# A change to a kernel

A Trainium2 kernel in raw Bass. Each change is traced through the code before it is run; then its result is given, and at the end why.

## The inputs

From the reference program:

~~~python
kernel_name = 'mk_prb_d2_jaxref_r8_78e25d'
~~~

The reference program's inputs, by name, type and shape:

~~~text
L0_attn_x: float32 [8, 256, 256]
L0_attn_Wq: float32 [256, 256]
L0_attn_Wk: float32 [256, 256]
L0_attn_Wv: float32 [256, 256]
L0_attn_Wo: float32 [256, 256]
L0_ffn_gate_w: float32 [8, 256]
L0_ffn_shared_wg: float32 [352, 256]
L0_ffn_shared_wu: float32 [352, 256]
L0_ffn_shared_wd: float32 [256, 352]
L0_ffn_exp_wg: float32 [8, 176, 256]
L0_ffn_exp_wu: float32 [8, 176, 256]
L0_ffn_exp_wd: float32 [8, 256, 176]
L1_attn_W_d_q: float32 [85, 256]
L1_attn_b_d_q: float32 [85]
L1_attn_q_norm_g: float32 [85]
L1_attn_q_norm_b: float32 [85]
L1_attn_W_u_q: float32 [256, 85]
L1_attn_b_u_q: float32 [256]
L1_attn_W_d_kv: float32 [136, 256]
L1_attn_b_d_kv: float32 [136]
L1_attn_kv_norm_g: float32 [128]
L1_attn_kv_norm_b: float32 [128]
L1_attn_W_u_kv: float32 [384, 128]
L1_attn_b_u_kv: float32 [384]
L1_attn_W_o: float32 [256, 256]
L1_attn_b_o: float32 [256]
L1_ffn_gate_W_packed: int32 [2048, 128]
L1_ffn_gate_scales: float32 [2048, 8]
L1_ffn_up_W_packed: int32 [2048, 128]
L1_ffn_up_scales: float32 [2048, 8]
L1_ffn_down_W_packed: int32 [256, 1024]
L1_ffn_down_scales: float32 [256, 64]
~~~

## The kernel

This version passes the check below. Parts that the changes do not touch are left out, as marked.

~~~python
from contextlib import ExitStack
import concourse.bass as bass
from concourse import mybir
F32 = mybir.dt.float32
F32R = mybir.dt.float32r
BF16 = mybir.dt.bfloat16
F16 = mybir.dt.float16
I32 = mybir.dt.int32
U16 = mybir.dt.uint16
U32 = mybir.dt.uint32
ALU = mybir.AluOpType
ACT = mybir.ActivationFunctionType
AX = mybir.AxisListType
P = 128
D = 256
KD = D // P
BATCHES, SEQ = 8, 256
TOKENS = BATCHES * SEQ
NT = 512
G = TOKENS // NT
# ... lines 21 to 25 left out
HALVES, HG = 2, 2
TT = HG * NT // P
TILES = 23
# ... lines 29 to 34 left out
DENOM = float(D) ** 0.5 / SEQ
MLP = 2048
T1 = MLP // P
H, DH, DN, DR = 16, 16, 8, 8
# ... lines 39 to 41 left out
SLOT = 6 * DH
MASKED = -1e30
Q_SLOTS = ((0, 1, 4), (2, 3), (5,))
K_SLOTS = ((0, 2, 5), (1, 3), (4,))
FILLS = (0, 1, 4, 5, 6, 7, 2, 3, 8, 9, 10, 11)
D_QR = D_Q + DR
C_BK, C_BQ, C_COS, C_SIN = 4, 6, 10, 12
COLS = 14
O_QKV = 3 * KD * D
O_O = 0
O_SG = O_O + KD * D
O_SU = O_SG + KD * SH_FF
O_SD = O_SU + KD * SU_W
O_E = O_SD + T0 * D
W0_COLS = O_E + N_EXP * E_COLS
PIECES0 = [(0, 896), (896, O_SD), (O_SD, O_E)] + [(O_E + e * E_COLS, O_E + (e + 1) * E_COLS) for e in range(N_EXP)]
R_MASK = P
R_DESC = R_MASK + N_EXP * TT
R_START = R_DESC + N_EXP
R_COLS = R_START + 24
ROUTE_STEPS = 31
ROUND = float(2 ** 23 + P - 1)
W4_BLOCK = 6 * 512
W4_LOADS = ((8, 12, 18), (12, 18, 21), (18, 24, 23))
A_DN = 0
A_UQ = A_DN + KD * 256
A_UKV = A_UQ + D
A_O = A_UKV + 2 * D
WA_COLS = A_O + KD * D
# ... lines 71 to 77 stand in the diff
F4_UNIT = 2.0 ** 14
W4_AT = dict(zip((8, 10, 12, 14, 16, 18, 20, 22, 24, 26, 30, 32, 34, 36, 38, 40, 42, 44), range(6, 2 * NQ)))
W4_ORDER = (6, 7, 8, 0, 1, 9, 10, 11, 4, 5, 2, 3)
IN_PLACE = 4
NP = 6
NE = 4
def transformer_blocks(nc, xT, xtok, w0, wa, turn_w, biasc, biasv, cols, spread_c, bo, ones_c, ident_c, identb_c,
                       mask_c, ones_rows, route_c, qs4, x1s, w4s, xs0, xs1, ys0, ys1, out):
    ctx = ExitStack()
    with ctx:
        def sb(name, shape, dt, where=ctx):
            return where.enter_context(nc.sbuf_tensor(name, shape, dt))
        def sem(name):
            return ctx.enter_context(nc.semaphore(name))
        wh = sb("wh", [P, W0_COLS], F32R)
        wl = sb("wl", [P, W0_COLS], F32R)
        ct = ExitStack()
        tok = sb("tok", [P, 3, 4, D], F32, ct)
        lgt0 = sb("lgt0", [P, NT], F32, ct)
        ct.close()
        ah = sb("ah", [P, WA_COLS], F32R)
        al = sb("al", [P, WA_COLS], F32R)
        x = sb("x", [P, 2, KD, NT], F32)
        ones = sb("ones", [P, P], F32)
        epsb = sb("epsb", [P, 1], F32)
        identf = sb("identf", [P, P], F32)
        slot = sb("slot", [P, HALVES, 2, TT], I32)
# ... lines 105 to 113 left out
        yl = sb("yl", [P, KD, SEQ], F32R, cy)
# ... lines 115 to 129 left out
        ce.close()
        ex = sb("ex", [P, 2, NT], F32)
        c0 = ExitStack()
        cl = ExitStack()
        late = sb("late", [P, 2 * O_QKV], F32, cl)
        cl.close()
        wqh = sb("wqh", [P, O_QKV], F32R, c0)
        wql = sb("wql", [P, O_QKV], F32R, c0)
        unit = sb("unit", [P, 1], F32, c0)
        rc = sb("rc", [P, R_COLS], F32, c0)
        bx = sb("bx", [P, 4, 6], F32, c0)
        mvx = sb("mvx", [P, G, 4, 2], F32, c0)
        sdx = sb("sdx", [P, G + 1, 4], F32, c0)
        rsx = sb("rsx", [P, G, 4], F32, c0)
        pick = sb("pick", [P, 2, N_EXP * TT], F32, c0)
        best = sb("best", [P, 2, TT], F32, c0)
        total = sb("total", [P, 2, TT], F32, c0)
        sizes = sb("sizes", [P, N_EXP], F32, c0)
        place_f = sb("place_f", [P, 2, TT], F32, c0)
        xn = sb("xn", [P, 4, D], F32, c0)
        lgt1 = sb("lgt1", [P, NT], F32, c0)
        cv = ExitStack()
        hth = sb("hth", [P, 2, D], F32R, cv)
        htl = sb("htl", [P, 2, D], F32R, cv)
        cv.close()
        vs = sb("vs", [P, 2, NT], F32, c0)
# ... lines 156 to 165 stand in the diff
        c0.close()
        c1 = ctx
        bc = sb("bc", [P, C_W], F32, c1)
        bv = sb("bv", [P, D], F32, c1)
        gb = sb("gb", [P, COLS], F32, c1)
        bqc = sb("bqc", [P, 2, KD], F32, c1)
        bout = sb("bout", [P, KD], F32, c1)
        spreadf = sb("spreadf", [P, P], F32, c1)
        ident = sb("ident", [P, P], BF16, c1)
        maskq = sb("maskq", [P, P], BF16, c1)
        maskk = sb("maskk", [P, P], BF16, c1)
        ys = sb("ys", [P, 8, DH + 1], F32, c1)
        yr = sb("yr", [P, 8], F32, c1)
        bst = sb("bst", [P, 4, 6], F32, c1)
        mv = sb("mv", [P, 4, 2], F32, c1)
        cstd = sb("cstd", [P, 4], F32, c1)
        crs = sb("crs", [P, 4], F32, c1)
        v3 = sb("v3", [P, 2, H, 3, DH + 1], BF16, c1)
        qT = sb("qT", [P, H, SEQ], BF16, c1)
        kT = sb("kT", [P, H, SEQ], BF16, c1)
        mx = sb("mx", [P, 2, H], F32, c1)
        nm = sb("nm", [P, 2, 2, H], BF16, c1)
        mT = sb("mT", [P, SEQ], BF16, c1)
        spread = sb("spread", [P, P], F32R, c1)
        c2 = ExitStack()
        std1 = sb("std1", [P, NT], F32, c2)
        c2.close()
        cth = sb("cth", [P, 2, SEQ], F32R, c1)
        ctl = sb("ctl", [P, 2, SEQ], F32R, c1)
        yh = ctl
        qp = sb("qp", [P, 3, KD, SEQ], BF16, c1)
        kp = sb("kp", [P, 3, KD, SEQ], BF16, c1)
        ph = sb("ph", [P, NP, NT], F16)
# ... lines 199 to 202 left out
        qf = flat(sq)[:, 0:KD * SEQ].rearrange("p (m t) -> p m t", m=KD)
# ... lines 204 to 208 left out
        ring = [ctx.enter_context(nc.psum_tensor(f"ring{i}", [P, NT], F32)) for i in range(4)]
        pm = ctx.enter_context(nc.psum_tensor("pm", [P, NT], F32))
        pv = ctx.enter_context(nc.psum_tensor("pv", [P, NT], F32))
# ... lines 212 to 219 left out
        s_wlo = [sem(f"weights_split{i}") for i in range(2)]
# ... lines 221 to 247 left out
        s_bits, s_sclh, s_scll, s_code, s_w4 = map(
            sem, ("bit_steps", "scales_hi", "scales_split", "codes", "w4_parts"))
# ... lines 250 to 258 left out
        s_s, s_mx, s_nm, s_mtr, s_mT = map(sem, ("score_bank", "score_max", "max_split", "max_turned", "max_in"))
# ... lines 260 to 262 left out
        s_sT, s_e, s_y, s_yst, s_yn = map(
# ... lines 264 to 350 left out
        def staged(n):
            if n < EARLY:
                return stage[:, n % NS, 0:pieces[n][0].shape[1]]
            half = WA_COLS // 2
            return (late[:, 8 * D:8 * D + half], xc[:, :, :].rearrange("p k t -> p (k t)")[:, 0:half],
                    sq[:, :, :].rearrange("p k t -> p (k t)")[:, 0:3 * D])[n - EARLY]
        lo_of = {0: [0, 2, 4, 6, 8, 10, 14], 1: [1, 3, 5, 7, 9, 11, 12, 13]}
        def w0k(off, width, k, a, b):
            return slice(off + k * width + a, off + k * width + b)
# ... lines 360 to 371 left out
        def step_of(unit):
            return 2 * W4_ORDER.index(unit // 2) + unit % 2
        STORES = NQ - IN_PLACE
        def gate_up_at(t, half, k):
            return t // 4 * W4_BLOCK + (KD * half + k) * QW + t % 4 * P
        def second_gate(t):
            return t in (9, 15)
        def down_at(t):
            return t // 4 * W4_BLOCK + (2 * KD + t % 2) * QW + t % 4 // 2 * D
        block = ctx.enter_context(nc.Block())
        @block.sync
        def _(sp):
            def tokens_in(g):
                sp.dma_start(token_rows(g), xtok[:, 4 * g:4 * g + 4, :]).then_inc(s_tok[g], 16)
            def piece(n):
                if NS <= n < EARLY:
                    sp.wait_ge(s_wlo[n % 2], lo_of[n % 2].index(n - NS) + 1)
# ... lines 389 to 402 left out
            def w4_out(k):
                if not in_place(k):
                    sp.wait_ge(s_w4, 2 * (k + 1))
                    sp.dma_start(w4s[:, unit_of(k), :, :], w4hl[:, k % 2, :, :].bitcast(F32)).then_inc(s_w4out[k % 2], 16)
                if k % 2 and k // 2 + 2 < NQ:
                    codes_in(k // 2 + 2)
            def w4_load(c):
# ... lines 410 to 414 left out
                for i, dst in enumerate((wh, wl)):
                    sp.dma_start(dst[:, a * QW:b * QW].rearrange("p (n c) -> p n c", c=QW).bitcast(F32),
# ... lines 417 to 431 left out
            def clear(h):
                rows = xs_d[h].rearrange("(t p) d -> p t d", p=P)
                sp.dma_start(rows, yg[:, 0, :].unsqueeze(1).to_broadcast([P, TILES, D])).then_inc(s_fill[h], 16)
            def small_in(i):
                t, src = ((bc[:, :], biasc.partition_broadcast(P)), (bv[:, :], biasv.partition_broadcast(P)),
                          (gb[:, :], cols), (bout[:, :], bo), (spreadf[:, :], spread_c),
                          (ident[:, :], identb_c.bitcast(BF16)), (maskq[:, :], mask_c[0].bitcast(BF16)),
                          (maskk[:, :], mask_c[1].bitcast(BF16)))[i]
                sp.dma_start(t, src).then_inc(s_const if i else s_bc, 16)
            tokens_in(0)
            piece(0)
            sp.dma_start(identf[:, :], ident_c).then_inc(s_ident, 16)
            piece(1)
            tokens_in(1)
            piece(2)
            piece(3)
            x_in(0)
            piece(4)
            piece(5)
            tokens_in(2)
            tokens_in(3)
            for t, src in ((ones, ones_c), (rc, route_c)):
                sp.dma_start(t[:, :], src).then_inc(s_const, 16)
            x_in(1)
            for n in range(6, 11):
                piece(n)
            x1_out(0)
            piece(11)
            piece(12)
            sp.wait_ge(s_zero, 1)
            clear(0)
# ... lines 463 to 496 stand in the diff
                    x1_out(3)
                if q == 4:
                    sp.wait_ge(s_out, 16 * G)
                    x_in(5)
                if 6 <= q < 14:
                    small_in(q - 6)
                if q == TILES + 21:
                    w4_load(0)
                if 12 <= q < 15:
                    piece(EARLY + q - 12)
            rows_store(HALVES * PAIRS - 2)
            rows_store(HALVES * PAIRS - 1)
            w4_load(1)
            sp.wait_ge(s_ey, HALVES * TILES)
            for done in s_yd:
                sp.wait_ge(done, 16 * PAIRS)
            sp.dma_start(kT[SLOT:SLOT + 2, :, :], ones_rows.bitcast(BF16)).then_inc(s_ones, 16)
            def place(nb):
                for m in range(KD):
                    rows = slice(8 * m, 8 * m + 8)
                    def q_slots(part):
                        for i in Q_SLOTS[part]:
                            sp.dma_start(qT[i * DH:(i + 1) * DH, rows, :], qp[:, part, m, :]).then_inc(s_slot[m], 16)
                    def k_slots(part):
                        for i in K_SLOTS[part]:
                            sp.dma_start(kT[i * DH:(i + 1) * DH, rows, :], kp[:, part, m, :]).then_inc(s_slot[m], 16)
                    if nb:
                        sp.wait_ge(s_sT, 12 * nb - 6 + 6 * m)
# ... lines 525 to 549 left out
        def _(pe):
            def prod(o, lo_hi_w, x_hi, x_lo, first, last):
                w_hi, w_lo = lo_hi_w
                pe.matmul(o, w_hi, x_hi, start=first, stop=False, skip_group_check=True)
                pe.matmul(o, w_lo, x_hi, start=False, stop=False, skip_group_check=True)
                return pe.matmul(o, w_hi, x_lo, start=False, stop=last, skip_group_check=True)
# ... lines 556 to 607 left out
            def counts(h):
# ... lines 609 to 612 left out
                pe.matmul(count_bank(h)[:, 0:n], rc[:, 0:P], rs[:, 0, :], start=True, stop=True, skip_group_check=True)
                pe.matmul(count_bank(h)[:, n:2 * n], ones[:, :], rs[:, 0, :], start=True, stop=True,
                          skip_group_check=True).then_inc(s_pfx, 1)
            def qkv(g, m, j):
                which, bank, done = ((2, (0, 3), s_v), (1, (1, 0), s_k), (0, (2, 1), s_q))[j]
# ... lines 618 to 624 left out
                for k in range(KD):
# ... lines 626 to 628 left out
                    mm = prod(ring[bank[m]][:, :], (wqh[:, s], wql[:, s]), xi[:, k, :], xo[:, k, :], k == 0, k == KD - 1)
                mm.then_inc(done, 1)
            def shared(g, t):
# ... lines 632 to 641 left out
                for o, off, width in ((ring[gate_bank(t)], O_SG, SH_FF), (up_bank(g, t), O_SU, SU_W)):
                    if t == T0 - 1:
                        rows = width - t * P
                    if o is pm:
                        continue
                    for k in range(KD):
                        s = w0k(off, width, k, t * P, t * P + rows)
# ... lines 649 to 684 left out
            def expert_in(q, at):
# ... lines 686 to 690 left out
                for k in range(KD):
                    tok = slice(t * D + k * P, t * D + (k + 1) * P)
                    xi, xo = hh[:, pp % 2, tok], hl[:, pp % 2, tok]
                    cols = bass.ds(at + (O_E + k * 2 * E_FF), 2 * E_FF)
                    pe.matmul(o, xi, wh[:, cols], start=k == 0, stop=False, skip_group_check=True)
                    pe.matmul(o, xi, wl[:, cols], start=False, stop=False, skip_group_check=True)
                    mm = pe.matmul(o, xo, wh[:, cols], start=False, stop=k == KD - 1, skip_group_check=True)
# ... lines 698 to 708 left out
            def expert_out(q, at):
# ... lines 710 to 716 left out
                for c in range(2):
                    tok = slice(c * P, (c + 1) * P)
                    gi, go = hth[0:E_CH, q % 2, tok], htl[0:E_CH, q % 2, tok]
                    cols = bass.ds(at + (O_E + 4 * E_FF + c * D), D)
                    pe.matmul(o, gi, wh[0:E_CH, cols], start=c == 0, stop=False, skip_group_check=True)
                    pe.matmul(o, gi, wl[0:E_CH, cols], start=False, stop=False, skip_group_check=True)
                    mm = pe.matmul(o, go, wh[0:E_CH, cols], start=False, stop=c == 1, skip_group_check=True)
                mm.then_inc(s_ey, 1)
            def latents(nb):
# ... lines 726 to 728 left out
                for t in range(2):
                    tok = slice(hb * SEQ + t * P, hb * SEQ + (t + 1) * P)
                    o = ring[2][:, t * 256:(t + 1) * 256]
                    for k in range(KD):
                        s = w0k(A_DN, 256, k, 0, 256)
                        xx = (xh[:, k, tok], xl[:, k, tok])
                        pe.matmul(o, xx[0], ah[:, s], start=k == 0, stop=False, skip_group_check=True)
                        pe.matmul(o, xx[1], ah[:, s], start=False, stop=False, skip_group_check=True)
                        mm = pe.matmul(o, xx[0], al[:, s], start=False, stop=k == KD - 1, skip_group_check=True)
                mm.then_inc(s_cps, 1)
            pe.wait_ge(s_zero, 1)
            for _ in range(WARM):
                pe.matmul(ring[3][:, :], yg[:, 0, 0:P], yg[:, :, :].rearrange("p a d -> p (a d)"), start=True, stop=True,
                          skip_group_check=True)
            pe.wait_ge(s_ident, 16)
            turn_tokens(0)
            pe.wait_ge(s_wlo[0], 1)
            pe.wait_ge(s_wlo[1], 1)
            qkv(0, 0, 0)
            for g in range(G):
# ... lines 749 to 758 left out
                if g == 0:
                    pe.wait_ge(s_wlo[0], 2)
                    pe.wait_ge(s_wlo[1], 2)
# ... lines 762 to 765 left out
                if g == 0:
                    pe.wait_ge(s_wlo[0], 3)
# ... lines 768 to 773 left out
                if g == G - 1:
                    for i in range(2):
                        pe.wait_ge(s_wlo[i], len([n for n in lo_of[i] if n < EARLY]))
                    turn_rows(0)
                shared_down(g, 2)
            at = [None] * HALVES * TILES
            pe.wait_ge(s_rt, ROUTE_STEPS)
            at[0] = expert_at(0)
            for q in range(HALVES * TILES):
                expert_in(q, at[q])
                if q == HALVES * TILES - 1:
                    for i in range(2):
                        pe.wait_ge(s_wlo[i], len(lo_of[i]))
                    normed(G)
                    latents(0)
                if q + 1 < HALVES * TILES:
                    if q + 1 == TILES:
                        pe.wait_ge(s_rt, ROUTE_STEPS * HALVES)
                    at[q + 1] = expert_at(q + 1)
# ... lines 793 to 806 left out
                if q >= 2:
                    expert_out(q - 2, at[q - 2])
            turn_gated(HALVES * TILES - 1)
            for q in (HALVES * TILES - 2, HALVES * TILES - 1):
                expert_out(q, at[q])
            def turn_latents(nb):
                pe.wait_ge(s_cn, 4 * (nb + 1))
                for t in range(2):
                    pe.transpose(ring[2][0:D_QR, t * P:(t + 1) * P], cn[:, t, 0:D_QR], identf[:, :])
                    mm = pe.transpose(ring[2][:, SEQ + t * P:SEQ + (t + 1) * P], cn[:, t, D_QR:], identf[:, :])
                mm.then_inc(s_ctr, 1)
            def up_q(nb):
                pe.wait_ge(s_ctl, 2 * nb + 2)
                for m in range(KD):
                    s = slice(A_UQ + m * P, A_UQ + (m + 1) * P)
                    mm = prod(ring[2][:, m * SEQ:(m + 1) * SEQ], (ah[0:D_Q, s], al[0:D_Q, s]), cth[0:D_Q, 0, :],
                              ctl[0:D_Q, 0, :], True, True)
                mm.then_inc(s_qkv, 1)
            def up_k(nb):
# ... lines 826 to 828 left out
                for m in range(KD):
                    s = slice(A_UKV + m * P, A_UKV + (m + 1) * P)
                    o = ring[2][:, m * SEQ:(m + 1) * SEQ]
                    for part in (cth, ctl):
                        pe.matmul(o, spread[0:D_QR, :], part[0:D_QR, 0, :], start=part is cth, stop=False,
                                  skip_group_check=True)
                    mm = prod(o, (ah[:, s], al[:, s]), cth[:, 1, :], ctl[:, 1, :], False, True)
                mm.then_inc(s_qkv, 1)
            def up_v(nb):
                pe.wait_ge(s_kr, 2 * nb + 2)
                off = A_UKV + D
                for t in range(2):
                    th, tl = cth[:, 1, t * P:(t + 1) * P], ctl[:, 1, t * P:(t + 1) * P]
                    o = ring[2][:, t * D:(t + 1) * D]
                    pe.matmul(o, th, ah[:, off:off + D], start=True, stop=False, skip_group_check=True)
                    pe.matmul(o, tl, ah[:, off:off + D], start=False, stop=False, skip_group_check=True)
                    mm = pe.matmul(o, th, al[:, off:off + D], start=False, stop=True, skip_group_check=True)
                mm.then_inc(s_qkv, 1)
            def scores(nb, *fills):
                for j in fills:
                    if j % 6 == 0:
                        pe.wait_ge(s_slot[j // 6], SLOTS * (nb + 1))
                    if j == 0:
                        if nb == 0:
                            pe.wait_ge(s_const, 16 * 9)
                            pe.wait_ge(s_prep, SETUP0 + SETUP1)
                        else:
                            pe.wait_ge(s_e, 12 * nb)
                    if j >= 2:
                        pe.wait_ge(s_mx, 12 * nb + j - 1)
                    f = FILLS[j]
                    i = 0 if f < 4 else 1
                    width = (i + 1) * P
# ... lines 862 to 872 stand in the diff
                for i in range(2):
                    mm = pe.transpose(mbank[0:2 * H, i * P:(i + 1) * P],
                                      nm[:, i, :, :].rearrange("p a h -> p (a h)"), ident[:, :])
                mm.then_inc(s_mtr, 1)
            def probs(nb, *fills):
                for f in fills:
                    if f == 0:
                        pe.wait_ge(s_ones, 16)
                        pe.wait_ge(s_md, 32 * (nb + 1))
                        pe.wait_ge(s_mx, 12 * nb + 12)
                    if f >= 2:
                        pe.wait_ge(s_e, 12 * nb + f - 1)
                    hg, part = f // 3, f % 3
                    kt = 0 if part < 2 else 1
                    heads = range(4 * hg + 2 * part, 4 * hg + 2 * part + 2) if kt == 0 else \
                        range(4 * hg, 4 * hg + 4)
# ... lines 889 to 899 stand in the diff
                pe.wait_ge(s_phd, n + 1)
                pe.wait_ge(s_plp, 2 * n + 2)
                pe.wait_ge(s_pld, n + 1)
                if hg == 0:
                    pe.wait_ge(s_mT, nb + 1)
                    pe.wait_ge(s_vsp, 4 * (nb + 1))
                else:
                    pe.wait_ge(s_yst, 2 * n - 1)
                bank = ring[3]
                for i in range(2):
                    for hn in range(4):
                        o = bank[:, (4 * i + hn) * 51:(4 * i + hn + 1) * 51]
                        for kt in range(i + 1):
                            if kt == 0:
                                slot, col = (3 * n + hn // 2) % NP, (hn % 2) * SEQ + i * P
                            else:
                                slot, col = (3 * n + 2) % NP, hn * P
                            vv = v3[:, kt, 4 * hg + hn, :, :].rearrange("p s d -> p (s d)")
                            pe.matmul(o, ph[:, slot, col:col + P], vv, start=kt == 0, stop=False,
                                      skip_group_check=True)
                            mm = pe.matmul(o, pl[:, slot, col:col + P], vv, start=False, stop=kt == i,
                                           skip_group_check=True)
                mm.then_inc(s_y, 1)
            def turn_y(nb):
                pe.wait_ge(s_yn, 4 * nb + 4)
                for m in range(KD):
                    for i in range(2):
                        mm = pe.transpose(ring[3][:, m * SEQ + i * P:m * SEQ + (i + 1) * P],
                                          y[:, i, 8 * m:8 * m + 8, :].rearrange("p h d -> p (h d)"), identf[:, :])
                mm.then_inc(s_ytr, 1)
            def project(nb):
                g, hb = nb // 2, nb % 2
                pe.wait_ge(s_yl, nb + 1)
                for m in range(KD):
                    for k in range(KD):
                        s = w0k(A_O, D, k, m * P, (m + 1) * P)
                        mm = prod(acc[:, m, hb * SEQ:(hb + 1) * SEQ], (ah[:, s], al[:, s]), yh[:, k, :],
                                  yl[:, k, :], False, False)
                mm.then_inc(s_ao, 1)
            def half1(g, t, half):
                bank = pv if half else ring[2] if second_gate(t) else pm
                for k in range(KD):
                    c = gate_up_at(t, half, k)
                    mm = prod(bank[:, :], (wh[:, c:c + P], wl[:, c:c + P]), xh[:, k, :], xl[:, k, :], k == 0,
# ... lines 944 to 1086 left out
        def _(a):
# ... lines 1088 to 1099 left out
            def weights(*which):
                for n in which:
                    a.wait_ge(s_stage[n % NS], 16 * (n // NS + 1))
                    if n == TURNED:
                        a.wait_ge(s_turnw, 3)
                    a.activation(pieces[n][1], staged(n), ACT.Copy).then_inc(s_whi, 1)
            def scales_hi(n):
                a.wait_ge(s_ws[n % 2], 16 * (n // 2 + 1))
                if n >= 2:
                    a.wait_ge(s_w4, 4 * (n - 1))
                a.activation(scl_h[:, n % 2, :], scl(n), ACT.Copy, scale=F4_UNIT).then_inc(s_sclh, 1)
            def activate(n, bank, rows, func):
# ... lines 1112 to 1114 left out
                a.activation(act[0:rows, n % 2, :], bank[0:rows, :], func).then_inc(s_act, 1)
# ... lines 1116 to 1177 left out
            def expert_rows(pp):
                n = pair_tiles(pp)
                a.wait_ge(s_ey, TILES * (pp // PAIRS) + 2 * (pp % PAIRS) + n)
                if 2 <= pp < HALVES * PAIRS - 1:
                    a.wait_ge(s_yd[pp % 2], 16 * (pp // 2))
                bank = (pm, pv)[pp % 2][:, 0:n * D].rearrange("p (t d) -> p t d", t=n)
                a.activation(rows_from(pp), bank, ACT.Copy).then_inc(s_yo, 1)
            a.wait_ge(s_prep, 1)
            a.activation(sdx[:, G, 0:1], epsb[:, :], ACT.Sqrt)
            token_std(0)
            weights(0, 1)
            tokens_hi(0)
            weights(2, 3)
            token_std(1)
            for g in range(G):
                v_scaled(g, 0)
                if g < G - 1:
                    tokens_hi(g + 1)
                v_scaled(g, 1)
                if g == 0:
                    weights(4)
                if g % HG:
                    logit_rows(g)
                vhat_hi(g, 0)
                if g == 1:
                    weights(8, 9)
# ... lines 1204 to 1215 stand in the diff
                    if t:
                        split_h(n - 1, ST_M[t - 1])
                    if g < 2:
                        weights(*(((5,), (6,), (7,)), ((10,), (11,), ()))[g][t])
                    if t == T0 - 1:
                        split_h(n, ST_M[t])
                if g == 0:
                    token_std(2)
# ... lines 1224 to 1232 stand in the diff
                    gated_hi(q - 1)
                if W4_AT.get(q, 1) % 2 == 0:
                    scales_hi(W4_AT[q] // 2)
                if q == 16:
                    a.wait_ge(s_disp[1], 16 * 2 * TT)
                    weights(13)
                if q == 18:
                    weights(14)
                if 8 <= q - TILES < 12:
                    weigh_first(q - TILES - 8)
                if q == TILES + 15:
                    ln_square(G)
                if q == TILES + 18:
                    ln_std(G)
                if q == TILES + 20:
                    ln_hi(G)
                if q >= 2 and pair_done(q - 2) is not None:
                    expert_rows(pair_done(q - 2))
            gated_hi(HALVES * TILES - 1)
            def latents_std(nb):
                a.wait_ge(s_bn, 8 * (nb + 1))
                a.activation(cstd[:, :], mv[:, :, 1], ACT.Sqrt, bias=epsb[:, :]).then_inc(s_cstd, 1)
            expert_rows(HALVES * PAIRS - 2)
            latents_std(0)
            expert_rows(HALVES * PAIRS - 1)
            def affine_latents(nb):
# ... lines 1259 to 1261 left out
                for w, rows in ((0, D_QR), (1, P)):
                    a.activation(ctf[0:rows, w, :], ring[2][0:rows, w * SEQ:(w + 1) * SEQ], ACT.Identity,
# ... lines 1264 to 1267 left out
            def q_first(nb):
# ... lines 1269 to 1274 left out
                for m in range(KD):
                    a.activation(qp[:, 0, m, :], ring[2][:, m * SEQ:(m + 1) * SEQ], ACT.Identity,
# ... lines 1277 to 1280 left out
            def k_first(nb):
                a.wait_ge(s_qkv, 3 * nb + 2)
                for m in range(KD):
                    a.activation(kp[:, 0, m, :], ring[2][:, m * SEQ:(m + 1) * SEQ], ACT.Identity,
# ... lines 1285 to 1288 left out
            def activate1(n):
                a.wait_ge(s_gate, n - T0 * G + 1)
                a.wait_ge(s_hl, n - 1)
                bank = ring[2] if second_gate((n - T0 * G) % T1) else pm
                a.activation(hf[:, n % 2, :], bank[:, :], ACT.Gelu_apprx_tanh).then_inc(s_act, 1)
            def place_max(nb):
                a.wait_ge(s_mtr, nb + 1)
                a.activation(mT[0:2 * H, :], ring[3][:, :].bitcast(BF16)[0:2 * H, 0:SEQ], ACT.Copy).then_inc(s_mT, 1)
                a.wait_ge(s_mT, nb + 1)
                for part in range(2):
                    a.dma_start(qT[SLOT + part:SLOT + part + 1, :, :], mT[part * H:(part + 1) * H, :]).then_inc(s_md, 16)
            def exponentials(nb, f):
                n = 12 * nb + f
                a.wait_ge(s_sT, n + 1)
# ... lines 1303 to 1404 left out
        def _(pool):
# ... lines 1406 to 1411 left out
            def weights(*which):
                for n in which:
                    pool.wait_ge(s_whi, n + 1)
                    low(pieces[n][2], staged(n), pieces[n][1]).then_inc(s_wlo[1], 1)
            def w4_parts(k):
                n = k // 2
                pool.wait_ge(s_code, k + 1)
                pool.wait_ge(s_scll, n + 1)
                at = unit_of(k) * QW
                if in_place(k):
                    pool.wait_ge(s_dn, T0 * G)
                    if at + QW > O_E + E_COLS:
                        pool.wait_ge(s_ey, TILES + 2 * N_EXP)
                    elif at + QW > O_E:
                        pool.wait_ge(s_ey, TILES + N_EXP)
                    hi, lo = wh[:, at:at + QW], wl[:, at:at + QW]
                else:
                    if stored(k):
                        pool.wait_ge(s_w4out[k % 2], 16 * stored(k))
                    hi, lo = w4hl[:, k % 2, 0, :], w4hl[:, k % 2, 1, :]
                w = codes_of(k).bitcast(F16).rearrange("p (n h) -> p n h", h=2)[:, :, 0]
                pool.tensor_tensor(hi, w, scl_h[:, n % 2, :], ALU.mult).then_inc(s_w4, 1)
                pool.tensor_tensor(lo, w, scl(n), ALU.mult).then_inc(s_w4, 1)
            def rows_out_to(h, *tiles):
                pool.wait_ge(s_rt, ROUTE_STEPS * h + 28)
                pool.wait_ge(s_fill[h], 16)
                for i in tiles:
                    for a in range(2):
                        pool.indirect_dma_start(xs_d[h][:, :], bass.IndirectOffsetOnAxis(ap=slot[:, h, a, i:i + 1], axis=0),
                                                tokens(HG * h + i // 4, i % 4), None).then_inc(s_disp[h], 16)
# ... lines 1442 to 1445 left out
                        pool.wait_ge(done, 16 * PAIRS // 2 * (1 if c == 0 else HALVES))
                if c == 0:
                    for done in s_fill:
                        pool.wait_ge(done, 16)
                elif c < 3:
                    pool.wait_ge(s_dn, T0 * G)
                elif c == 3:
                    pool.wait_ge(s_disp[1], 16 * 2 * TT)
                else:
                    pool.wait_ge(s_cbt, c // 4 * 4)
                    if c >= 8:
                        pool.wait_ge(s_plp, 16 * (c // 4 - 1))
                        pool.wait_ge(s_pld, 8 * (c // 4 - 1))
                for a in range(2):
                    pool.indirect_dma_start(back_rows(c)[:, a, :], None, ys_d[h][:, :],
                                            bass.IndirectOffsetOnAxis(ap=slot[:, h, a, i:i + 1], axis=0)).then_inc(
                        s_gat[c % 4], 16)
            pool.memset(yg[:, :, :], 0.0).then_inc(s_zero, 1)
            weights(1, 3)
            split_h(0, ST_M[0])
            weights(5)
            split_h(1, ST_M[1])
            split_h(2, ST_M[2])
            weights(7, 9)
            split_h(3, ST_M[0])
            split_h(4, ST_M[1])
# ... lines 1472 to 1494 stand in the diff
            for k in range(11, 16):
                w4_parts(k)
            for c in range(4):
                rows_back(c)
            w4_parts(16)
            w4_parts(17)
            w4_parts(18)
            w4_parts(19)
            for k in range(20, 23):
                rows_back(k - 16)
                w4_parts(k)
            w4_parts(23)
            pool.wait_ge(s_res, G)
            pool.wait_ge(s_ey, HALVES * TILES)
            pool.memset(v3[:, :, :, :, DH:], 0.0).then_inc(s_prep, 1)
            pool.wait_ge(s_prep, SETUP0 + 1)
            pool.memset(v3[:, :, :, 0, DH:], 1.0).then_inc(s_prep, 1)
            pool.wait_ge(s_prep, SETUP0 + SETUP1)
            def split_values(nb):
                if nb:
                    pool.wait_ge(s_y, 4 * nb)
                pool.wait_ge(s_vb, nb + 1)
                n = 4 * nb
                part = lambda i: v3[:, :, :, i, 0:DH]
                pool.tensor_copy(part(0), vf).then_inc(s_vsp, 1)
                pool.wait_ge(s_vsp, n + 1)
# ... lines 1521 to 1565 left out
        def _(v):
            def sub(dst, src, hi):
                return v.tensor_tensor(dst, src, hi.bitcast(F32), ALU.subtract)
            def ln_centre(n):
# ... lines 1570 to 1573 left out
                mean = ln_bank(n).unsqueeze(1).to_broadcast([P, KD, NT])
# ... lines 1575 to 1580 left out
            def ln_scale(n):
                v.wait_ge(s_rstd, 4 * (n - G + 1))
                v.tensor_tensor(xc[:, :, :], xc[:, :, :], std_of(n)[:, :].unsqueeze(1).to_broadcast([P, KD, NT]),
# ... lines 1584 to 1587 left out
            def weights(*which):
                for n in which:
                    v.wait_ge(s_whi, n + 1)
                    sub(pieces[n][2], staged(n), pieces[n][1]).then_inc(s_wlo[0], 1)
# ... lines 1592 to 1614 left out
            over_e = lambda ap: ap.unsqueeze(2).to_broadcast([P, TT, N_EXP])
            over_i = lambda ap: ap.unsqueeze(2).to_broadcast([P, N_EXP, TT])
            def choose(h, a):
                n = ROUTE_STEPS * h + 6 * a
                desc = rc[:, R_DESC:R_DESC + N_EXP].unsqueeze(1).to_broadcast([P, TT, N_EXP])
# ... lines 1620 to 1639 left out
            def shares(h):
# ... lines 1641 to 1648 left out
                v.scalar_tensor_tensor(out=share[:, h, :, :], in0=best[:, :, :], scalar=ROUTE_SCALE,
                                       in1=total[:, 1:2, :].to_broadcast([P, 2, TT]), op0=ALU.mult,
                                       op1=ALU.mult).then_inc(s_rt, 1)
            def offsets(h):
# ... lines 1653 to 1667 left out
                v.tensor_tensor_scan(end, unit[:, :].to_broadcast([P, N_EXP]), sizes[:, :], 0.0, ALU.mult,
# ... lines 1669 to 1671 left out
            def positions(h):
# ... lines 1673 to 1680 left out
                v.tensor_tensor(rt[:, 1:3, :], pick[:, :, :], rt[:, 3:4, :].to_broadcast([P, 2, n]),
# ... lines 1682 to 1687 left out
            def owners(h):
                r = ROUTE_STEPS * h
                past = rs[0:1, 0:3, :].rearrange("p a b -> p (a b)").rearrange("p (j e) -> p j e", e=N_EXP)
                v.tensor_tensor(past, rc[0:1, R_START:R_START + 24].unsqueeze(2).to_broadcast([1, 24, N_EXP]),
                                filled[0:1, 2:3, :].to_broadcast([1, 24, N_EXP]), ALU.is_ge).then_inc(s_rt, 1)
# ... lines 1693 to 1697 left out
            def attention(g, m):
# ... lines 1699 to 1705 left out
                for b in range(NT // SEQ):
                    cols = slice(b * SEQ, (b + 1) * SEQ)
                    v.tensor_tensor_scan(kvt[:, m, cols], unit[:, :].to_broadcast([P, SEQ]), vfl[:, m, cols], 0.0,
# ... lines 1709 to 1773 left out
            def gated(n, bank, rows):
# ... lines 1775 to 1779 left out
                v.tensor_tensor(hf[0:rows, n % 2, :], act[0:rows, n % 2, :], bank[0:rows, :],
# ... lines 1781 to 1783 left out
            def codes(k):
                code_bits(k)
                code_join(k)
            token_stats(0)
            token_norm(0)
            weights(0)
# ... lines 1790 to 1792 left out
            weights(2)
            v.wait_ge(s_prep, SETUP0)
            for g in range(G):
# ... lines 1796 to 1798 left out
                attention(g, 1)
                vhat_lo(g, 0)
                vhat_lo(g, 1)
                if g == 0:
                    weights(4)
                if g % HG:
                    choose(g // HG, 0)
                for t in range(T0):
                    gated(g * T0 + t, up_bank(g, t), ST_M[t])
                    if g == 0 and t == 0:
                        token_stats(2)
                        token_stats(3)
                    if g == 0 and t == 1:
                        weights(6)
                    if g == 0 and t == 2:
                        token_norm(2)
                        token_norm(3)
                    if g == 1 and t == 0:
                        weights(8)
                    if g == 1 and t == 1:
                        choose(0, 1)
                    if g == 1 and t == 2:
                        shares(0)
                        weights(10)
                        offsets(0)
                        positions(0)
# ... lines 1825 to 1842 stand in the diff
                        owners(1)
                if g in (0, 2):
                    residual(g)
            seg = (slice(0, D_Q), slice(D_QR, D_QR + D_KV))
            def bias_latents(nb):
                v.wait_ge(s_cps, nb + 1)
                if nb == 0:
                    v.wait_ge(s_bc, 16)
                both = lambda ap: ap.unsqueeze(1).to_broadcast([P, 2, ap.shape[1]])
                v.tensor_tensor(c[:, :, :], ring[2][:, :].rearrange("p (t n) -> p t n", t=2)[:, :, 0:C_W], both(bc[:, :]),
                                ALU.add).then_inc(s_c, 1)
            def latent_stats(nb):
                v.wait_ge(s_c, nb + 1)
                for t in range(2):
                    for w in range(2):
                        v.bn_stats(bst[:, 2 * t + w, :], c[:, t, seg[w]]).then_inc(s_bn, 1)
            def latent_spread(nb):
                v.wait_ge(s_bn, 8 * nb + 4)
                for i in range(4):
                    v.bn_aggr(mv[:, i, :], bst[:, i, :]).then_inc(s_bn, 1)
            rows_lo(0)
            residual(G - 1)
            for q in range(HALVES * TILES):
                expert_gated(q)
                if turned_in(q) is not None:
                    rows_lo(turned_in(q))
                if q == HALVES * TILES - 1:
# ... lines 1870 to 1875 stand in the diff
                    turn_weights()
                if q == 18:
                    weights(14)
                if 8 <= q - TILES < 12:
                    weigh_rows(q - TILES - 8)
                if q == TILES + 11:
                    add_rows(0)
                    add_rows(1)
                if q == TILES + 13:
                    add_rows(2)
                    add_rows(3)
                if q == TILES + 15:
                    ln_centre(G)
                if q == TILES + 18:
                    ln_inverse(G, 0, 1)
                if q == TILES + 19:
                    ln_inverse(G, 2, 3)
                if q == TILES + 19:
                    ln_scale(G)
                if q == TILES + 21:
                    ln_lo(G)
            latent_stats(0)
            gated_lo(HALVES * TILES - 1)
            latent_spread(0)
            v.wait_ge(s_res, G)
            def gated1(n):
# ... lines 1902 to 1918 left out
            tiles = lambda bank: bank[:, :].rearrange("p (t n) -> p t n", t=2)
            both = lambda ap: ap.unsqueeze(1).to_broadcast([P, 2, ap.shape[1]])
# ... lines 1921 to 1926 left out
            def q_rest(nb):
                v.wait_ge(s_q0, 2 * nb + 2)
                for m in range(KD):
                    v.scalar_tensor_tensor(out=qf[:, m, :], in0=ring[2][:, m * SEQ:(m + 1) * SEQ],
# ... lines 1931 to 1935 left out
            def k_rest(nb):
                v.wait_ge(s_k0, 2 * nb + 2)
                for m in range(KD):
                    v.scalar_tensor_tensor(out=kf[:, m, :], in0=ring[2][:, m * SEQ:(m + 1) * SEQ],
# ... lines 1940 to 1950 left out
            def maxima(nb, *fills):
                for j in fills:
                    v.wait_ge(s_s, 12 * nb + j + 1)
# ... lines 1954 to 1965 left out
            def normalize(nb, hg):
# ... lines 1967 to 1970 left out
                bank = ring[3][:, 0:8 * 51].rearrange("p (x s d) -> p x d s", x=8, s=3)
                v.tensor_reduce(ys[:, :, :], bank, AX.X, ALU.add).then_inc(s_yst, 1)
# ... lines 1973 to 1975 left out
                v.tensor_tensor(y[:, :, 4 * hg:4 * hg + 4, :],
                                ys[:, :, 0:DH].rearrange("p (i h) d -> p i h d", i=2),
                                yr[:, :].rearrange("p (i h) -> p i h", i=2).unsqueeze(3).to_broadcast([P, 2, 4, DH]),
# ... lines 1979 to 2109 left out
def _layouts(i):
# ... lines 2111 to 2165 left out
    up = lambda w: w[order].T.reshape(P, 4, QW)
    down = a["L1_ffn_down_W_packed"].T[:, perm].reshape(8, P, D).transpose(1, 0, 2).reshape(P, 4, QW)
    by_block = lambda *kinds: np.concatenate([w[:, i:i + 1] for i in range(4) for w in kinds], 1)
    q4 = by_block(up(a["L1_ffn_gate_W_packed"]), up(a["L1_ffn_up_W_packed"]), down)
    ups = lambda w: np.repeat(w[order].T, 16, 0).reshape(P, 4, QW)
    downs = np.repeat(a["L1_ffn_down_scales"].T[:, perm], 16, 0).reshape(8, P, D).transpose(1, 0, 2).reshape(P, 4, QW)
# ... lines 2172 to 2182 left out
    return {
# ... lines 2184 to 2188 left out
        "ones_rows": bf16(np.ones((2, H * SEQ), f)).reshape(2, H, SEQ),
        "qs4": np.stack([q4.astype(np.int32), np.ascontiguousarray(s4, f).view(np.int32)], 2),
    }
def kernel(**inputs):
# ... lines 2193 to 2205 left out
    args["w4s"] = nc.dram_tensor("w4s", (P, 2 * NQ, 2, QW), F32, kind="Internal").ap()
# ... lines 2207 to 2209 left out
    return np.ascontiguousarray(o.transpose(2, 0, 1)).reshape(BATCHES, SEQ, D)
~~~

## The check

Each version is built for the chip and then run in the instruction-level simulator with its race detector on. The run must end, and the outputs must be finite and agree with the reference within bounds. A version can fail by a data race, a semaphore race, a deadlock, NaN or inf, wrong values, a read of memory that it has not written, or a refusal by the build. The simulator fills memory that was never written with NaN and refuses most reads of bytes that still belong to an earlier tile.

## Change 1, to the kernel above

~~~diff
--- before.py
+++ after.py
@@ -71,7 +71,7 @@
 NS = 4
 STAGE = E_COLS
 EARLY, TURN_W = 13, 15
-WARM = 7
+WARM = 5
 FLIGHT = 4
 QW = 512
 NQ = 3 * MLP // QW
@@ -156,10 +156,10 @@
         cs = ExitStack()
         stage = sb("stage", [P, NS, STAGE], F32, cs)
         cs.close()
+        w4hl = sb("w4hl", [P, 2, 2, QW], F32R, c0)
         ws = sb("ws", [P, 2, 2, QW], I32, c0)
         even = sb("even", [P, 2, QW], I32, c0)
         scl_h = sb("scl_h", [P, 2, QW], BF16, c0)
-        w4hl = sb("w4hl", [P, 2, 2, QW], F32R, c0)
         vhh, vhl = hh, hl
         vfl = hf
         kvt = vs
@@ -463,34 +463,33 @@
             sp.wait_ge(s_out, 16)
             x_in(2)
             for i in range(2):
-                sp.wait_ge(s_wlo[i], len([n for n in lo_of[i] if n < EARLY]))
+                sp.wait_ge(s_wlo[i], len([n for n in lo_of[i] if n < EARLY - 1]))
             for n in range(2):
                 codes_in(n)
             x1_out(1)
             sp.wait_ge(s_out, 16 * 2)
             x_in(3)
             clear(1)
-            w4_out(0)
-            w4_out(1)
             x1_out(2)
             sp.wait_ge(s_out, 16 * 3)
             x_in(4)
-            w4_out(2)
-            w4_out(3)
             rows_load(0)
             rows_load(1)
+            w4_out(0)
+            w4_out(1)
             for q in range(HALVES * TILES):
                 if q == 0:
                     rows_load(2)
                     rows_load(3)
+                    w4_out(2)
                     rows_load(4)
                 turned = turned_in(q)
                 if turned is not None and turned + FLIGHT < HALVES * PAIRS:
                     rows_load(turned + FLIGHT)
                 if q >= 3 and pair_done(q - 3) is not None:
                     rows_store(pair_done(q - 3))
-                if q in (6, 7):
-                    w4_out(q - 2)
+                if q in (4, 7, 10):
+                    w4_out(q // 3 + 2)
                 if q - 3 in W4_AT:
                     w4_out(W4_AT[q - 3])
                 if q == 2:
@@ -862,11 +861,13 @@
                     heads = range(4 * f, 4 * f + 4) if i == 0 else range(2 * (f - 4), 2 * (f - 4) + 2)
                     for n, h in enumerate(heads):
                         o = ring[j % 2][:, n * width:(n + 1) * width]
-                        pe.matmul(o, qT[0:SLOT, h, i * P:(i + 1) * P], kT[0:SLOT, h, 0:width], start=True, stop=False,
+                        pe.matmul(o, qT[0:SLOT, h, i * P:(i + 1) * P], kT[0:SLOT, h, 0:width], start=n == 0, stop=False,
                                   skip_group_check=True)
-                        mm = pe.matmul(o[:, i * P:(i + 1) * P], ident[:, :], maskq[:, :], start=False, stop=True,
-                                       skip_group_check=True)
-                    mm.then_inc(s_s, 1)
+                    on_diagonal(ring[j % 2], len(heads), i * P, maskq).then_inc(s_s, 1)
+            def on_diagonal(bank, heads, at, mask):
+                blocks = bank[:, :].rearrange("p (n w) -> p n w", n=heads)[:, :, at:at + P]
+                return pe.matmul(blocks, ident[:, :], mask[:, :].unsqueeze(1).to_broadcast([P, heads, P]), start=False,
+                                 stop=True, skip_group_check=True)
             def turn_max(nb):
                 pe.wait_ge(s_nm, 2 * nb + 2)
                 mbank = ring[3][:, :].bitcast(BF16)
@@ -889,11 +890,9 @@
                     width = SEQ - kt * P
                     for n, h in enumerate(heads):
                         o = ring[f % 2][:, n * width:(n + 1) * width]
-                        pe.matmul(o, kT[0:SLOT + 2, h, kt * P:(kt + 1) * P], qT[0:SLOT + 2, h, kt * P:SEQ], start=True,
+                        pe.matmul(o, kT[0:SLOT + 2, h, kt * P:(kt + 1) * P], qT[0:SLOT + 2, h, kt * P:SEQ], start=n == 0,
                                   stop=False, skip_group_check=True)
-                        mm = pe.matmul(o[:, 0:P], ident[:, :], maskk[:, :], start=False, stop=True,
-                                       skip_group_check=True)
-                    mm.then_inc(s_sT, 1)
+                    on_diagonal(ring[f % 2], len(heads), 0, maskk).then_inc(s_sT, 1)
             def values(nb, hg):
                 n = 4 * nb + hg
                 pe.wait_ge(s_pha, 2 * n + 2)
@@ -1204,12 +1203,8 @@
                 if g % HG:
                     scores_of(g // HG)
                 vhat_hi(g, 1)
-                if g == G - 1:
-                    scales_hi(2)
                 for t in range(T0):
                     n = g * T0 + t
-                    if g == 2 and t:
-                        scales_hi(t - 1)
                     if t == T0 - 1 and g % HG == 0:
                         logit_rows(g)
                     activate(n, ring[gate_bank(t)], ST_M[t], ACT.Silu)
@@ -1224,9 +1219,14 @@
                     token_std(3)
                 if g == 1:
                     weights(12)
+                if g == 2:
+                    scales_hi(0)
+                    scales_hi(1)
             rows_hi(0)
             for q in range(HALVES * TILES):
                 expert_act(q)
+                if q == 1:
+                    scales_hi(2)
                 if turned_in(q) is not None:
                     rows_hi(turned_in(q))
                 if q >= 1:
@@ -1472,23 +1472,27 @@
             split_h(5, ST_M[2])
             rows_out_to(0, 0, 1)
             weights(11)
-            rows_out_to(0, 2, 3)
-            weights(12)
-            rows_out_to(0, 4, 5)
+            rows_out_to(0, 2)
             split_h(6, ST_M[0])
-            rows_out_to(0, 6)
+            rows_out_to(0, 3, 4)
             split_h(7, ST_M[1])
             split_h(8, ST_M[2])
-            rows_out_to(0, 7)
-            for k in range(4):
-                w4_parts(k)
+            weights(12)
+            rows_out_to(0, 5, 6, 7)
+            pool.wait_ge(s_wlo[1], lo_of[1].index(12) + 1)
+            w4_parts(0)
+            w4_parts(1)
             split_h(9, ST_M[0])
+            w4_parts(2)
             split_h(10, ST_M[1])
             split_h(11, ST_M[2])
-            rows_out_to(1, 0, 1, 2, 3)
+            rows_out_to(1, 0, 1)
+            w4_parts(3)
+            rows_out_to(1, 2, 3)
             w4_parts(4)
+            rows_out_to(1, 4, 5)
             w4_parts(5)
-            rows_out_to(1, 4, 5, 6, 7)
+            rows_out_to(1, 6, 7)
             for k in range(6, 11):
                 w4_parts(k)
             weights(13)
@@ -1825,18 +1829,12 @@
                         residual(1)
                     if g == 2 and t == 0:
                         owners(0)
-                    if g == 2 and t == 1:
-                        codes(0)
-                        codes(1)
                     if g == 2 and t == 2:
-                        codes(2)
-                        codes(3)
+                        for k in range(4):
+                            codes(k)
                     if g == 3 and t == 0:
                         choose(1, 1)
                         shares(1)
-                    if g == 3 and t == 1:
-                        codes(4)
-                        codes(5)
                     if g == 3 and t == 2:
                         offsets(1)
                         positions(1)
@@ -1870,6 +1868,8 @@
                     bias_latents(0)
                 if q >= 1:
                     gated_lo(q - 1)
+                if q in (2, 3):
+                    codes(q + 2)
                 if q - 1 in W4_AT:
                     codes(W4_AT[q - 1])
                 if q == 17:
~~~

### Trace

1. Inventory, in diff order.
   - `WARM` goes from 7 to 5.
   - `w4hl` moves ahead of `ws`, `even`, `scl_h` in `c0`, over the closed `stage`.
   - The `sync` wait on `s_wlo` drops piece 12. `w4_out(0..5)` move later, `rows_load(0)`, `rows_load(1)` earlier.
   - `scores` and `probs` use `start=n == 0` and one strided mask matmul, `on_diagonal`, in `ring[0..1]`.
   - Scalar `scales_hi(0..2)` move; gpsimd gets new orders of `rows_out_to`, `weights(12)`, `w4_parts`; vector `codes(0..5)` move.

2. `WARM`. Five matmuls write `ring[3]` instead of seven, all `start=True`, reading `yg` after `s_zero`. No semaphore counts them. Closed.

3. Front of the moved buffers, against `stage`. `w4hl` is 2\*2\*512\*4 = 8192 B, `ws` 8192, `even` 4096, `scl_h` 2048. Relative to the start of `stage`: `w4hl` 0..8191, `ws` 8192..16383, `even` 16384..20479, `scl_h` 20480..22527. `PIECES0[0]` has 896 columns, so a slot is at least 3584 B. Piece 12 has slot 12 % 4 = 0. Slot 0 stays below 8192 unless `E_COLS` exceeds 2048, and four such slots would pass 32 KiB. With 4\*E_FF + 2\*D columns and E_FF = 176, `E_COLS` is 1216. So `ws` touches slots 1, 2 and 3, pieces 9, 10 and 11.
   The waits become 6 on `s_wlo[0]` (0,2,4,6,8,10) and 6 on `s_wlo[1]` (1,3,5,7,9,11). Both are met before `codes_in(0)`.
   The first write of `w4hl` is `w4_parts(0)`, behind `weights(12)` (which waits `s_whi` 13, so the scalar read is done) and `pool.wait_ge(s_wlo[1], lo_of[1].index(12) + 1)` = 7. Slots 1 and 2 are covered through `s_code`, `s_ws` and the sync wait. Closed.

4. Mask matmuls. For `i`=0: four heads, width 128, `at`=0. For `i`=1: two heads, width 256, `at`=128, N=256. `probs`: two heads of width 256, or four of 128, `at`=0. The largest N is 512, one bank. Does one `start` per bank lose a head? The PSUM page of the Trainium skill says the first clears the bits of the whole bank on all four quadrants; later heads write disjoint columns with clear bits and overwrite. The mask then finds set bits and adds. The moving operand is bf16 with a zero step inside the free dims, partitions still on dim 0. `on_diagonal` is bound before `scores` is called. Values equal the old ones.

5. Order of `codes` and scales. `s_code` still rises 0..3 (g=2, t=2), 4 and 5 (q=2, 3), then 6 at q=9. `scales_hi(0)`, `scales_hi(1)` come after scalar's g=2 loop, which needs `gated(8)`; vector runs `gated(8)` before `codes(0)`. If `codes` awaits `s_sclh`, no cycle appears. `scales_hi(2)` at q=1 waits `s_ws[0]` 32 and `s_w4` 4; `codes_in(2)` is issued in `w4_out(1)`, before the sync q loop. Closed.

6. Ping-pong of `w4hl`. `w4_parts(2)` needs `w4_out(0)`, issued behind `x1_out(2)`, `x_in(4)`, `rows_load(0)`, `rows_load(1)`. `residual(2)` needs `split_h(8)`, already done on gpsimd; all of `rows_out_to(0, ...)` (0,1; 2; 3,4; 5,6,7) is issued before `w4_parts(0)`. `rows_load`'s own waits are left out.
   Later: `w4_out(2)` at q=0; q=4 gives 4//3+2 = 3, q=7 gives 4, q=10 gives 5, q=11 gives 6. `w4_parts(6)` needs `codes(6)`, whose `scales_hi(3)` at q=8 needs `codes_in(3)` from q=4 and `s_w4` 8. Each is earlier. Half 1 tiles are 0..7 once each. No cycle in the printed lines.

7. Tail of the moved buffers: which layer-two tensors now lie over `w4hl`? `c1` starts where `c0` started. In `c0` before `stage`: `wqh`+`wql` 12288, `unit` 4, `rc` about 896, `bx`..`rsx` 368, `pick`..`place_f` about 736, `xn` 4096, `lgt1` 2048, `vs` 4096: about 24530. So `w4hl` spans about 24530..32720, slot 0 to 28630, slot 1 beyond.
   In `c1`: `bc` about 800, `bv` through `crs` about 3120, `v3` 3264, `qT`+`kT` 16384, `mx`, `nm`, `mT`, `spread` 1280: `cth` starts near 24850, `ctl` near 26900, `qp` near 28940, `kp` near 32020, `ph` 35090..41230. Formerly `w4hl` lay at about 38870..47060, over the tail of `ph`. Now it lies under the tail of `spread`, `cth`, `ctl`, `qp` and the head of `kp`.

8. Who closes the last reads of `w4hl`? Stored units are those whose `W4_ORDER` entry is not below `IN_PLACE`, the last being k=18 and k=19; `w4_out(18)` is issued at q=37, `w4_out(19)` at q=39, with completion on `s_w4out`. `w4_parts(18)`, `w4_parts(19)` await only the previous stores in their slots, and in-place units await none. The natural remaining waiter is `w4_load`, which reads `w4s` back; its wait is in left-out lines, and it first runs at q = 23+21 = 44 on sync.
   Old `ph` was written after `probs` products, behind `pe.wait_ge(s_ones, 16)`, issued after `w4_load(0)` and `w4_load(1)`: a chain existed.

9. Does `affine_latents(0)` have such a chain? It writes `ctf`, then `cth`/`ctl` follow, ahead of `place` and `probs`. The inputs are `s_cps`, `s_c`, `s_bn`, `s_cstd`, `s_cn`, `s_ctr`; none comes from sync after q=44. Scalar's `expert_rows(22)` awaits `s_yd[0]` 16\*11, the last being `rows_store(20)`, issued at q=43, before `w4_load(0)`; pp=23 is exempt. Could queue order help? The DMA page says completion is not FIFO per issuing engine, so a later store's semaphore proves nothing for an earlier `w4_out` on SDMA engines that the later store does not use.
   The old `ws` under `cth` must have been guarded by a gpsimd completion (such as `s_w4` or `s_prep`), but those count the parts' writes, not the DMA's reads. Lines 1259 to 1261 are left out and unchanged; a wait there reaching `s_w4out` would close it.

10. `ws` now under `kp` and `ph`: these are written after `cth` by the same chains, so the guard that protected `ws` before still precedes them. Closed on that ordering.

11. Weighing. The PSUM change and the early aliasing hold. The open place is the final `w4_out(18)`/`w4_out(19)` reads of `w4hl` against the first writes of `cth`, `ctl`, `qp`: far apart in time, but as far as steps 8 and 9 follow it, no printed semaphore orders them. The forecast is a data race there, with a pass if an unseen wait covers it.

Verdict before the run: it fails with a data race (chance of passing: 46 in 100).

### Result

The version passed the check. It also gave the right result on a Trainium2 chip.

## Why change 1 passed

A near version produced NaN or inf:

~~~text
NonfiniteError: ph has 381 nonfinite elements, 0.58135986328125%
~~~

From that version to this one:

~~~diff
--- before.py
+++ after.py
@@ -862,5 +862,5 @@
                     for n, h in enumerate(heads):
                         o = ring[j % 2][:, n * width:(n + 1) * width]
-                        pe.matmul(o, qT[0:SLOT, h, i * P:(i + 1) * P], kT[0:SLOT, h, 0:width], start=True, stop=False,
+                        pe.matmul(o, qT[0:SLOT, h, i * P:(i + 1) * P], kT[0:SLOT, h, 0:width], start=n == 0, stop=False,
                                   skip_group_check=True)
                     on_diagonal(ring[j % 2], len(heads), i * P, maskq).then_inc(s_s, 1)
@@ -891,5 +891,5 @@
                     for n, h in enumerate(heads):
                         o = ring[f % 2][:, n * width:(n + 1) * width]
-                        pe.matmul(o, kT[0:SLOT + 2, h, kt * P:(kt + 1) * P], qT[0:SLOT + 2, h, kt * P:SEQ], start=True,
+                        pe.matmul(o, kT[0:SLOT + 2, h, kt * P:(kt + 1) * P], qT[0:SLOT + 2, h, kt * P:SEQ], start=n == 0,
                                   stop=False, skip_group_check=True)
                     on_diagonal(ring[f % 2], len(heads), 0, maskk).then_inc(s_sT, 1)
~~~

The easiest place to break is the merged mask product. `on_diagonal` runs after all heads of a fill, with `start=False`, and must add to every head's columns. On trn2 a `start=True` product clears the written-bits of its whole 2 KiB bank on the quadrants it writes, not only its own columns (the PSUM page). With `start=n == 0` only head 0 clears; later heads find clear bits, overwrite their disjoint columns and set them, so the mask adds everywhere.

The near version has `start=True` at both sites. Each head then clears its predecessors' bits, and only the last head's survive. The mask overwrites the other heads' diagonal blocks.

The message, "ph has 381 nonfinite elements, 0.58135986328125%", fits 381 of 128 × 512 = 65536, one `ph` slot. The route is likely this: in `scores` with `i` = 0, heads 0 to 2 of a fill keep only the mask, so their maximum can be too small; in `probs` the pair's last head, such as head 1, keeps its true score, and its exponential overflows F16. The message does not name that route. The old kernel also used `start=True` per head, but there each head's mask product followed at once, before the next clear.

The trace in hindsight. Step 4 found the deciding rule and closed it rightly. Steps 8 and 9 left an ordering open, and in step 11 "no printed semaphore orders them" became the finding, a race of the last `w4_out` reads of `w4hl` with `cth`, `ctl` and `qp`. It assumed that an ordering not followed to its end was missing. The simulator run, with its race detector on, reported no such race, and the chip result was right; which wait orders the pair is not shown by any run.

The trace had shown no race there: `w4_out` and `w4_parts` show that `s_w4out` counts these stores, the wait in `w4_load` is in left-out lines, and the addresses in step 7 were approximate, with `C_W` estimated. The accumulation in step 4 was fully traced and held, but it says nothing about that ordering. Step 11 turned the open question into a verdict of failure.

Step 9 was also too narrow in naming only lines 1259 to 1261 as a place for such a wait: `latents`, which feeds the same chain, has left-out lines too (726 to 728).

Step 10 did not name the guard of `ws`. It rests on the old kernel having passed with `ws` under `cth`, which is weaker than a named wait, but its conclusion agrees with the run.

To carry over. When per-head mask products are merged into one later product over a shared PSUM bank, check that only the first product into that bank has `start` set, because on trn2 each `start` clears the written-bits of the whole bank on the quadrants written.
